# A change to a kernel

A Trainium2 kernel in raw Bass. Each change is traced through the code before it is run; then its result is given, and at the end why.

## The inputs

From the reference program:

~~~python
kernel_name = 'mk_lm_tower_d2_tok_ids512_r4_e5d470'
~~~

The reference program's inputs, by name, type and shape:

~~~text
x: int32 [128, 128]
L0_tok_conv_w: float32 [128, 8000, 3]
L0_attn_Wq: float32 [128, 128]
L0_attn_Wk: float32 [128, 128]
L0_attn_Wv: float32 [128, 128]
L0_attn_gn_weight: float32 [128]
L0_attn_gn_bias: float32 [128]
L0_ffn_gate_w: float32 [128, 8]
L0_ffn_gate_b: float32 [8]
L0_ffn_w1: float32 [8, 128, 512]
L0_ffn_b1: float32 [8, 512]
L0_ffn_w2: float32 [8, 512, 128]
L0_ffn_b2: float32 [8, 128]
L1_attn_wq: complex64 [8, 16, 16]
L1_attn_wk: complex64 [8, 16, 16]
L1_attn_wv: complex64 [8, 16, 16]
L1_attn_w1: complex64 [128, 128]
L1_attn_w2: complex64 [128, 128]
L1_attn_gn_scale: float32 [128]
L1_attn_gn_bias: float32 [128]
L1_ffn_gfc1_w: float32 [128, 128]
L1_ffn_gfc1_b: float32 [128]
L1_ffn_gfc2_w: float32 [8, 128]
L1_ffn_gfc2_b: float32 [8]
L1_ffn_W1: float32 [512, 128]
L1_ffn_b1: float32 [512]
L1_ffn_W2: float32 [128, 512]
L1_ffn_b2: float32 [128]
L1_ffn_ln_g: float32 [128]
L1_ffn_ln_b: float32 [128]
L1_ffn_tv_W1: float32 [8, 512, 128]
L1_ffn_tv_b1: float32 [8, 512]
L1_ffn_tv_W2: float32 [8, 128, 512]
L1_ffn_tv_b2: float32 [8, 128]
L1_ffn_tv_ln_g: float32 [8, 128]
L1_ffn_tv_ln_b: float32 [8, 128]
~~~

## The kernel

This version passes the check below. Parts that the changes do not touch are left out, as marked.

~~~python
from contextlib import ExitStack
import numpy as np
import concourse.bass as bass
from concourse import mybir
ALU = mybir.AluOpType
ACT = mybir.ActivationFunctionType
AX = mybir.AxisListType
F32 = mybir.dt.float32
I32 = mybir.dt.int32
U32 = mybir.dt.uint32
P = 128
T = 128
D = 128
NB = 128
GB = 4
GT = GB * T
NG = NB // GB
# ... lines 18 to 27 left out
SLOTS = (2 * NB * T) // TILE + E - 1
# ... lines 29 to 35 left out
class Group:
    def __init__(self, n, par, turn):
        self.n, self.par, self.turn = n, par, turn
    def is_past(self, m):
        return not isinstance(self.n, int) or self.n >= m
    def after(self):
        return Group(self.n + 1, 1 - self.par, self.turn + self.par)
    def before(self):
        return Group(self.n - 1, 1 - self.par, self.turn - (1 - self.par))
HEAD = 4
def run_groups(eng, step, tail=2):
    for n in range(HEAD):
        step(Group(n, n % 2, n // 2), "first" if n == 0 else "middle")
    with eng.Fori(0, (NG - HEAD - tail) // 2) as j:
        step(Group(j * 2 + HEAD, 0, j + HEAD // 2), "middle")
        step(Group(j * 2 + HEAD + 1, 1, j + HEAD // 2), "middle")
    for n in range(NG - tail, NG):
        step(Group(n, n % 2, n // 2), {NG - 1: "last", NG - 2: "last but one"}.get(n, "near the end"))
def over(ap, shape):
    return ap.to_broadcast(shape)
def retention_phase(nc, h_all, w_all, pos_all, counts, sent_d, ids_d, table_d, wq_d, wqs_d, wkkv_d,
                    gn_w_d, gn_b_d, tabs_d, tabs_c_d, gate_w_d, gate_c_d):
    with ExitStack() as ctx:
# ... lines 59 to 75 left out
        shift_dn, shift_up, ident, earlier, ones = (tabs_c[:, i * P:(i + 1) * P] for i in range(5))
# ... lines 77 to 86 left out
        both = sb("both", [P, GB, E])
# ... lines 88 to 108 left out
        taken = sb("taken", [P, GB + 1, E])
        spot = sb("place", [P, GB, E])
# ... lines 111 to 130 left out
        ids_ready = sem("ids_ready")
        tok_made = sem("tok_made")
        h_ready = sem("h_ready")
# ... lines 134 to 163 left out
        fin_done = sem("fin_done")
        mid_stats = sem("mid_stats")
# ... lines 166 to 175 left out
        top_ready = sem("top_ready")
        index_ready = sem("index_ready")
        chosen_step = sem("chosen_step")
# ... lines 179 to 181 left out
        placed = sem("placed")
# ... lines 183 to 204 left out
        def _(pool):
            def take_ids(g):
                if g.is_past(2):
                    pool.wait_ge(h_ready, g.n - 1)
                pool.tensor_copy(cur_ids[:, g.par * GB:(g.par + 1) * GB],
                                 ids[:, bass.ds(g.n * GB, GB)]).then_inc(ids_ready, 1)
            def gather(g):
                p = g.par
                for b in range(GB):
                    pool.indirect_dma_start(
                        out=rows[:, p, b, :], out_offset=None, in_=table_d,
                        in_offset=bass.IndirectOffsetOnAxis(ap=cur_ids[:, p * GB + b:p * GB + b + 1], axis=0),
                    ).then_inc(gathered[p], 16)
            def scatter(g):
                pool.wait_ge(placed, g.n + 1)
# ... lines 220 to 226 left out
            def k_sum(g):
                pool.wait_ge(krot_ready, g.n * GB + GB)
                if g.is_past(1):
                    pool.wait_ge(kcen_ready, g.n)
                pool.tensor_tensor(kx[:], k_parts[:, :, 0:D], k_parts[:, :, D:2 * D], ALU.add).then_inc(kx_ready, 1)
            def q_sum(g):
                pool.wait_ge(qrot_ready, g.n * 2 + 2)
                if g.is_past(1):
                    pool.wait_ge(q_ready, g.n)
                pool.tensor_tensor(qx[:], qa[:], qb[:], ALU.add).then_inc(qx_ready, 1)
            def k_square(g):
                pool.wait_ge(kcen_ready, g.n + 1)
                pool.tensor_tensor(ksq[:], kcen[:], kcen[:], ALU.mult).then_inc(ksq_ready, 1)
            pool.memset(eps[:], EPS).then_inc(consts, 1)
            pool.memset(vpad[:], 0.0).then_inc(consts, 1)
            pool.wait_ge(loaded, 16 * LOADS)
            g0, g1 = Group(0, 0, 0), Group(1, 1, 0)
            take_ids(g0)
            take_ids(g1)
            pool.wait_ge(ids_ready, 2)
            gather(g0)
            gather(g1)
            q_sum(g0)
            k_sum(g0)
            k_square(g0)
            for n in (2, 3):
                g = Group(n, n % 2, n // 2)
                take_ids(g)
                pool.wait_ge(ids_ready, n + 1)
                gather(g)
# ... lines 257 to 274 stand in the diff
            for i in range(2):
                pool.wait_ge(scattered[i], (NG // 2) * (2 * GB) * 16)
        @block.tensor
        def _(pe):
            def tok(g):
                pe.wait_ge(gathered[g.par], g.turn * (16 * GB) + 16 * GB)
                if g.is_past(1):
                    pe.wait_ge(xT_ready, g.n)
                nc.tensor.matmul(x_bank[:], shift_dn, rows[:, g.par, :, 0:D], start=True, stop=False)
                nc.tensor.matmul(x_bank[:], shift_up, rows[:, g.par, :, 2 * D:3 * D],
                                 start=False, stop=True).then_inc(tok_made, 1)
            def turn_x(g):
                pe.wait_ge(xn_ready, g.n + 1)
                for b in range(GB):
                    m = nc.tensor.transpose(x_bank[:, b * T:(b + 1) * T], xn[:, b, :], ident)
                m.then_inc(x_turned, 1)
            def q_proj(g, i):
                if i == 0:
                    pe.wait_ge(xT_ready, g.n + 1)
                    if g.is_past(1):
                        pe.wait_ge(kT_ready, g.n)
                elif g.is_past(1):
                    pe.wait_ge(v_ready, g.n * GB)
                nc.tensor.matmul(k_bank[i][:], (wq, wqs)[i][:], xT[:, g.par, :], start=True,
                                 stop=True).then_inc(q_full, 1)
# ... lines 300 to 306 left out
            def turn_k(g):
                pe.wait_ge(kn_ready, g.n + 1)
                pe.wait_ge(v_ready, g.n * GB + 3)
                for b in range(GB):
                    m = nc.tensor.transpose(k_bank[0][:, b * T:(b + 1) * T], kn[:, b, :], ident)
                m.then_inc(k_turned, 1)
            def scores(g, u):
                bp, r = u // 4, u % 4
                if u == 0:
                    pe.wait_ge(q_ready, g.n + 1)
                    pe.wait_ge(kT_ready, g.n + 1)
                if u >= 3 or g.is_past(1):
                    pe.wait_ge(mask_done, g.n * 8 + (bank_user(u) + 1))
                rr = slice(32 * r, 32 * r + 32)
                for i in range(2):
                    b = 2 * bp + i
                    m = nc.tensor.matmul(score_bank[u % 3][:, i * 256:(i + 1) * 256], kT[rr, g.par, b, :],
                                         qeo[rr, g.par, b, :, :], start=True, stop=True)
                m.then_inc(scored, 1)
            def pv(g, u):
                bp, r = u // 4, u % 4
                if u == 0:
                    pe.wait_ge(v_ready, g.n * GB + GB)
                    if g.is_past(1):
                        pe.wait_ge(outT_ready, g.n)
                pe.wait_ge(mask_done, g.n * 8 + (u + 1))
                for i in range(2):
                    b = 2 * bp + i
                    for a in range(2):
                        m = nc.tensor.matmul(
                            out_bank[32 * r:32 * r + 32, b * T:(b + 1) * T],
                            vpad[:, g.par, b, r, 2 * a:2 * a + 2, :], masked[:, u % 4, i, a, :],
                            start=(a == 0), stop=(a == 1))
# ... lines 340 to 349 stand in the diff
                    m = nc.tensor.transpose(route_bank[:, b * T:(b + 1) * T], xn_mid[:, g.par, b, :], ident)
                m.then_inc(mid_turned, 1)
            def gate(g):
                pe.wait_ge(mid_xT, g.n + 1)
                for b in range(GB):
                    m = nc.tensor.matmul(route_bank[:, b * E:(b + 1) * E], xT_mid[:, b * T:(b + 1) * T],
                                         gate_w[:], start=True, stop=True)
# ... lines 357 to 365 stand in the diff
                for b in range(GB):
                    m = nc.tensor.transpose(route_bank[:, b * T:(b + 1) * T], outT[:, b * T:(b + 1) * T], ident)
                m.then_inc(out_turned, 1)
            def rank_tokens(g):
                pe.wait_ge(counted, g.n * GB + GB)
                pe.wait_ge(lg_ready, g.n + 1)
                nc.tensor.matmul(route_bank[:, 0:GB * E], earlier, both[:], start=True, stop=False)
                nc.tensor.matmul(route_bank[:, 0:GB * E], ones, taken[:, 0:GB, :],
                                 start=False, stop=True).then_inc(ranked, 1)
            def step(g, place):
                nxt = None if place == "last" else g.after()
# ... lines 377 to 429 stand in the diff
            pe.wait_ge(loaded, 16 * LOADS)
            pe.wait_ge(consts, 2)
            g0, g1 = Group(0, 0, 0), Group(1, 1, 0)
            tok(g0)
            turn_x(g0)
            q_proj(g0, 0)
            q_proj(g0, 1)
            for b in range(GB):
                kkv(g0, b)
            turn_k(g0)
            tok(g1)
            turn_x(g1)
            run_groups(pe, step)
        @block.scalar
        def _(act):
            def x_copy(g):
                act.wait_ge(x_turned, g.n + 1)
                if g.is_past(2):
                    act.wait_ge(outT_ready, g.n - 1)
                nc.scalar.activation(xT[:, g.par, :], x_bank[:], ACT.Copy).then_inc(xT_ready, 1)
            def v_copy(g, b):
                act.wait_ge(krot_ready, g.n * GB + (b + 1))
                nc.scalar.activation(
                    vpad[:, g.par, b, :, 0:4:3, :],
                    k_bank[b % 2][:, 2 * D:3 * D].rearrange("p (r a i) -> p r a i", r=4, a=2), ACT.Copy,
                ).then_inc(v_ready, 1)
# ... lines 456 to 458 left out
            def normalise(g):
                act.wait_ge(shift_ready, g.n + 1)
                if g.is_past(1):
                    act.wait_ge(x_turned, g.n)
                for b in range(GB):
                    s = nc.scalar.activation(xn[:, b, :], h_all[:, bass.ds(g.n * GB + b, 1), :], ACT.Identity,
                                             scale=rstd[:, b:b + 1], bias=shift[:, b:b + 1])
                s.then_inc(xn_ready, 1)
# ... lines 467 to 474 left out
            def mid_ln_std(g):
                act.wait_ge(mid_mv, g.n + 1)
                nc.scalar.activation(std_mid[:], mv_mid[:, :, 1], ACT.Sqrt, bias=eps[:, 0:1]).then_inc(mid_std, 1)
            def mid_copy(g):
                act.wait_ge(mid_turned, g.n + 1)
                nc.scalar.activation(xT_mid[:], route_bank[:], ACT.Copy).then_inc(mid_xT, 1)
            def gate_keep(g):
                act.wait_ge(top_ready, g.n + 1)
                at = bass.ds(g.n * GB, GB)
                nc.scalar.activation(lg_all[:, at, :], lg[:], ACT.Copy)
                nc.scalar.activation(top_all[:, at, :], top[:, :, 0:2], ACT.Copy).then_inc(kept, 1)
            def k_std(g):
                act.wait_ge(kvs_ready, g.n + 1)
                nc.scalar.activation(kstd[:], kvs[:], ACT.Sqrt, scale=1.0 / DH,
                                     bias=eps[:, 0:1]).then_inc(kstd_ready, 1)
            def q_sigmoid(g):
                act.wait_ge(qx_ready, g.n + 1)
                nc.scalar.activation(qsig[:], qx[:], ACT.Sigmoid).then_inc(qsig_ready, 1)
            def k_copy(g):
                act.wait_ge(k_turned, g.n + 1)
                nc.scalar.activation(kT[:, g.par, :, :], k_bank[0][:].rearrange("p (b t) -> p b t", b=GB),
                                     ACT.Identity, scale=gn_w[:, 0:1], bias=gn_b[:, 0:1]).then_inc(kT_ready, 1)
            def step(g, place):
                nxt = None if place == "last" else g.after()
                ahead = None if place in ("last", "last but one") else nxt.after()
                prev = None if place == "first" else g.before()
# ... lines 501 to 536 stand in the diff
            ln_std(g0)
            normalise(g0)
            x_copy(g0)
            q_sigmoid(g0)
            for b in range(GB):
                v_copy(g0, b)
            k_std(g0)
            k_copy(g0)
            ln_std(g1)
            normalise(g1)
            run_groups(act, step)
            act.wait_ge(weights_step, 2)
            nc.scalar.activation(lg_all[:], lg_all[:], ACT.Exp).then_inc(weights_step, 1)
            nc.scalar.activation(top_all[:, :, 1], top_all[:, :, 1], ACT.Exp).then_inc(weights_step, 1)
            act.wait_ge(weights_step, 7)
            for k, sign in ((0, -1.0), (1, 1.0)):
                nc.scalar.activation(w_all[:, :, k], share[:], ACT.Sigmoid, scale=sign).then_inc(weights_step, 1)
        @block.vector
        def _(dve):
            v = nc.vector
            def heads(x):
                return x.rearrange("p b (h i) -> p (b h) i", h=HEADS)
            def of_group(g):
                return bass.ds(g.n * GB, GB)
            def mask(g, u):
                dve.wait_ge(scored, g.n * 8 + (u + 1))
                if u >= 4 or g.is_past(1):
                    dve.wait_ge(pv_done, g.n * 8 + (u - 3))
                v.tensor_tensor(
                    masked[:, u % 4, :, :, :].rearrange("p i a t -> p (i a) t"),
                    score_bank[u % 3][:].rearrange("p (x t) -> p x t", t=T),
                    over(decay.unsqueeze(1), [P, 4, T]), ALU.mult).then_inc(mask_done, 1)
            def h_sum(g):
                dve.wait_ge(tok_made, g.n + 1)
                v.tensor_tensor(h_all[:, of_group(g), :], x_bank[:].rearrange("p (b d) -> p b d", b=GB),
                                rows[:, g.par, :, D:2 * D], ALU.add).then_inc(h_ready, 1)
# ... lines 573 to 586 left out
            def k_rotate(g, b):
                dve.wait_ge(k_full, g.n * GB + (b + 1))
                if b == 0 and g.is_past(1):
                    dve.wait_ge(kx_ready, g.n)
                v.tensor_tensor(k_parts[:, b, :], k_bank[b % 2][:, 0:2 * D], tabs[:, 0:2, :].rearrange("p a d -> p (a d)"),
                                ALU.mult).then_inc(krot_ready, 1)
            def q_rotate(g, i):
                dve.wait_ge(q_full, g.n * 2 + (i + 1))
                if i == 0 and g.is_past(1):
                    dve.wait_ge(qx_ready, g.n)
                v.tensor_tensor(
                    (qa, qb)[i][:].rearrange("p (b t) -> p b t", b=GB), k_bank[i][:].rearrange("p (b t) -> p b t", b=GB),
                    over((cos_c, sin_c)[i].unsqueeze(1), [P, GB, T]), ALU.mult).then_inc(qrot_ready, 1)
            def k_center(g):
                dve.wait_ge(kx_ready, g.n + 1)
                v.tensor_reduce(ksum[:], heads(kx[:]), AX.X, ALU.add).then_inc(ksum_ready, 1)
                dve.wait_ge(ksum_ready, g.n + 1)
                v.scalar_tensor_tensor(
                    out=heads(kcen[:]), in0=over(ksum[:].unsqueeze(2), [P, GB * HEADS, DH]), scalar=-1.0 / DH,
                    in1=heads(kx[:]), op0=ALU.mult, op1=ALU.add).then_inc(kcen_ready, 1)
            def k_var(g):
                dve.wait_ge(ksq_ready, g.n + 1)
                v.tensor_reduce(kvs[:], heads(ksq[:]), AX.X, ALU.add).then_inc(kvs_ready, 1)
            def k_scale(g):
                dve.wait_ge(kstd_ready, g.n + 1)
                v.reciprocal(krs[:], kstd[:]).then_inc(krs_ready, 1)
                dve.wait_ge(krs_ready, g.n + 1)
                if g.is_past(1):
                    dve.wait_ge(kT_ready, g.n)
                v.tensor_tensor(heads(kn[:]), heads(kcen[:]), over(krs[:].unsqueeze(2), [P, GB * HEADS, DH]),
                                ALU.mult).then_inc(kn_ready, 1)
            def q_silu(g):
                dve.wait_ge(qsig_ready, g.n + 1)
                for a, m in ((0, even_mask), (1, odd_mask)):
                    s = v.scalar_tensor_tensor(
                        out=qeo[:, g.par, :, a, :], in0=qx[:].rearrange("p (b t) -> p b t", b=GB), scalar=m,
                        in1=qsig[:].rearrange("p (b t) -> p b t", b=GB), op0=ALU.mult, op1=ALU.mult)
                s.then_inc(q_ready, 1)
            def add_x(g):
                dve.wait_ge(pv_done, g.n * 8 + 8)
                v.tensor_tensor(outT[:], out_bank[:], xT[:, g.par, :], ALU.add).then_inc(outT_ready, 1)
            def finish(g):
                dve.wait_ge(out_turned, g.n + 1)
                v.scalar_tensor_tensor(out=h_all[:, of_group(g), :], in0=route_bank[:].rearrange("p (b d) -> p b d", b=GB),
                                       scalar=0.0, in1=h_all[:, of_group(g), :],
                                       op0=ALU.max, op1=ALU.add).then_inc(fin_done, 1)
            def mid_ln_stats(g):
                for b in range(GB):
                    s = v.bn_stats(stats_mid[:, b, :], h_all[:, bass.ds(g.n * GB + b, 1), :])
                s.then_inc(mid_stats, 1)
            def mid_mean_var(g):
                for b in range(GB):
                    s = v.bn_aggr(mv_mid[:, b, :], stats_mid[:, b, :])
                s.then_inc(mid_mv, 1)
            def mid_ln_scale(g):
                dve.wait_ge(mid_std, g.n + 1)
                v.reciprocal(rstd_mid[:], std_mid[:]).then_inc(mid_rstd, 1)
                dve.wait_ge(mid_rstd, g.n + 1)
                v.scalar_tensor_tensor(out=shift_mid[:], in0=mv_mid[:, :, 0], scalar=-1.0, in1=rstd_mid[:],
                                       op0=ALU.mult, op1=ALU.mult).then_inc(mid_shift, 1)
            def gate_sum(g):
                dve.wait_ge(gated, g.n + 1)
                if g.is_past(1):
# ... lines 650 to 656 stand in the diff
                s.then_inc(top_ready, 1)
            def find_index(g):
                for b in range(GB):
                    s = v.max_index(index[:, b, :], top[:, b, :], lg[:, b, :])
                s.then_inc(index_ready, 1)
# ... lines 662 to 676 stand in the diff
            def place_tokens(g):
                dve.wait_ge(ranked, g.n + 1)
                v.tensor_tensor(spot[:], route_bank[:, 0:GB * E].rearrange("p (b e) -> p b e", b=GB), region,
                                ALU.add).then_inc(place_step, 1)
                dve.wait_ge(place_step, g.n * 3 + 1)
                for k in range(2):
                    s = v.tensor_tensor(picked[:, :, k, :], spot[:], one_hot[:, :, k, :], ALU.mult)
                s.then_inc(place_step, 1)
                dve.wait_ge(place_step, g.n * 3 + 2)
                v.tensor_reduce(pos_f[:], picked[:], AX.X, ALU.add).then_inc(place_step, 1)
                dve.wait_ge(place_step, g.n * 3 + 3)
                if g.is_past(2):
                    dve.wait_ge(pos_kept, g.n - 1)
                    dve.wait_ge(scattered[g.par], g.turn * (2 * GB * 16))
                v.tensor_copy(pos_cur[:, g.par, :, :], pos_f[:]).then_inc(placed, 1)
            def step(g, place):
                nxt = None if place == "last" else g.after()
# ... lines 694 to 777 stand in the diff
                    mid_ln_stats(g)
# ... lines 779 to 784 stand in the diff
            dve.wait_ge(loaded, 16 * LOADS)
            dve.wait_ge(consts, 2)
            v.memset(taken[:], 0.0).then_inc(consts, 1)
            dve.wait_ge(consts, 3)
            g0, g1 = Group(0, 0, 0), Group(1, 1, 0)
            h_sum(g0)
            dve.wait_ge(h_ready, 1)
            ln_stats(g0)
            dve.wait_ge(stats_ready, 1)
            mean_var(g0)
            ln_scale(g0)
            q_rotate(g0, 0)
            q_rotate(g0, 1)
            for b in range(GB):
                k_rotate(g0, b)
            q_silu(g0)
            k_center(g0)
            k_var(g0)
            k_scale(g0)
            h_sum(g1)
            dve.wait_ge(h_ready, 2)
            ln_stats(g1)
            dve.wait_ge(stats_ready, 2)
            mean_var(g1)
            ln_scale(g1)
            run_groups(dve, step)
            dve.wait_ge(kept, NG)
# ... lines 812 to 821 left out
def experts_phase(nc, pos_all, counts, sent_d, done_d, pack_d, slot_d, ident_d):
    with ExitStack() as ctx:
# ... lines 824 to 838 left out
        before = sb("before", [P, SLOTS, E])
# ... lines 840 to 875 left out
        def run_slots(eng, step):
            step(Group(0, 0, 0), "first")
            step(Group(1, 1, 0), "middle")
            with eng.Fori(0, (SLOTS - 3) // 2) as j:
                step(Group(j * 2 + 2, 0, j + 1), "middle")
                step(Group(j * 2 + 3, 1, j + 1), "middle")
            step(Group(SLOTS - 1, 0, (SLOTS - 1) // 2), "last")
# ... lines 883 to 925 left out
        def _(pe):
# ... lines 927 to 956 left out
            def step(s, place):
                up(s)
                if place != "first":
                    turn_back(s.before())
                if place != "last":
                    turn_x(s.after())
                down(s)
                if place == "last":
# ... lines 965 to 988 left out
        def _(dve):
# ... lines 990 to 1005 left out
            then(v.tensor_tensor(before[:], behind[:], over(tiles[:].unsqueeze(1), [P, SLOTS, E]), ALU.mult))
            then(v.tensor_reduce(start_f[:], before[:], AX.X, ALU.add))
# ... lines 1008 to 1032 left out
            def step(s, place):
                relu(s, 1)
                relu(s, 3)
                if place != "first":
                    y_copy(s.before())
                if place != "last":
                    x_copy(s.after())
                if place == "last":
# ... lines 1041 to 1063 left out
def complex_retention_phase(nc, h_all, w_all, pos_all, done_d, wqk_d, wv_d, w1_d, w2_d, gn_d, decay_d, ident_d):
    with ExitStack() as ctx:
# ... lines 1066 to 1111 left out
        h_ready = sem("h_ready")
# ... lines 1113 to 1151 left out
        def _(pool):
            def take_pos(g):
                if g.is_past(2):
                    pool.wait_ge(h_ready, g.n - 1)
                pool.tensor_copy(cur_pos[:, g.par, :, :], pos_all[:, bass.ds(g.n * GB, GB), :]).then_inc(pos_ready, 1)
            def gather(g):
                for b in range(GB):
                    for k in range(2):
                        pool.indirect_dma_start(
                            out=rows[:, g.par, b, k, :], out_offset=None, in_=done_d,
                            in_offset=bass.IndirectOffsetOnAxis(ap=cur_pos[:, g.par, b, k:k + 1], axis=0),
                        ).then_inc(gathered[g.par], 16)
# ... lines 1164 to 1171 left out
            gather(Group(0, 0, 0))
            gather(Group(1, 1, 0))
            def step(g, place):
                if place not in ("last", "last but one"):
                    take_pos(g.after().after())
                    pool.wait_ge(pos_ready, g.n + 3)
                if place != "first":
                    y_square(g.before())
                if place not in ("last", "last but one"):
                    gather(g.after().after())
                if place == "last":
# ... lines 1183 to 1186 left out
        def _(pe):
# ... lines 1188 to 1204 left out
            def gate(g):
                pe.wait_ge(proj_ready, g.n * 6 + 5)
                nc.tensor.matmul(work[1][:], w1[:], xT[:], start=True, stop=True).then_inc(work_full[1], 1)
# ... lines 1208 to 1216 left out
            def light(g, i):
                if i == X_STEP:
                    turn_x(g)
                elif i < GATE_STEP:
                    project(g, i - PROJ_STEP)
                elif i == GATE_STEP:
                    gate(g)
                else:
                    v_proj(g, i - V_STEP)
            def scores(g, u):
                b, r = u // 4, u % 4
                if u == 0:
                    pe.wait_ge(proj_ready, g.n * 6 + 6)
                if u >= 4 or g.is_past(1):
                    pe.wait_ge(mask_done, g.n * UNITS + (u - 3))
                rr = slice(32 * r, 32 * r + 32)
                for a in range(2):
                    m = nc.tensor.matmul(score_bank[r][:, a * 256:(a + 1) * 256], kT[rr, g.par, a, b, :],
                                         q2[rr, g.par, a, b, :, :], start=True, stop=True)
                m.then_inc(scored, 1)
            def pv(g, u):
# ... lines 1238 to 1250 left out
            def turn_out(g):
                pe.wait_ge(outT_ready, g.n + 1)
                if g.is_past(1):
                    pe.wait_ge(h_done, g.n)
                for b in range(GB):
                    m = nc.tensor.transpose(post_bank[:, b * T:(b + 1) * T], outT[:, b * T:(b + 1) * T], ident[:])
                m.then_inc(y_turned, 1)
# ... lines 1258 to 1268 left out
            def step(g, place):
                nxt = None if place == "last" else g.after()
                for u in range(UNITS):
                    scores(g, u)
                    if u:
                        pv(g, u - 1)
                    if place != "first":
                        if u == 1:
                            turn_out(g.before())
                        if u == 6:
                            turn_yn(g.before())
                        if u == 10:
                            project_out(g.before())
                    if nxt and 4 <= u < 14:
                        light(nxt, u - 4)
                pv(g, UNITS - 1)
                if place == "last":
                    turn_out(g)
# ... lines 1287 to 1295 left out
        def _(act):
# ... lines 1297 to 1311 left out
            def v_copy(g, i):
                act.wait_ge(work_full[i], uses(g, V_STEP + i) + 1)
                src = work[i][:].rearrange("p (b c h i) -> p b c h i", b=2, c=2, h=HEADS)
                for c in range(2):
                    nc.scalar.activation(vpad[:, g.par, c, 2 * i:2 * i + 2, :, 0:DH], src[:, :, c, :, :],
                                         ACT.Copy).then_inc(v_ready, 1)
# ... lines 1318 to 1330 left out
            def step(g, place):
                nxt = None if place == "last" else g.after()
                if place != "first":
                    out_copy(g.before())
                if nxt:
                    ln_std(nxt)
                if place != "first":
                    y_std(g.before())
# ... lines 1339 to 1342 left out
                if place != "first":
                    yn_copy(g.before())
                if nxt:
# ... lines 1346 to 1348 left out
                    v_copy(nxt, 0)
                    v_copy(nxt, 1)
                if place == "last":
# ... lines 1352 to 1362 left out
            v_copy(g0, 0)
            v_copy(g0, 1)
            run_groups(act, step)
        @block.vector
        def _(dve):
            v = nc.vector
            def combine(g):
# ... lines 1370 to 1382 left out
                s.then_inc(h_ready, 1)
# ... lines 1384 to 1391 left out
            def normalise(g):
                dve.wait_ge(std_ready, g.n + 1)
                v.reciprocal(rstd[:], std[:]).then_inc(rstd_ready, 1)
                dve.wait_ge(rstd_ready, g.n + 1)
                if g.is_past(1):
                    dve.wait_ge(xT_ready, g.n)
                for b in range(GB):
                    s = v.tensor_scalar(xn[:, b, :], h_all[:, bass.ds(g.n * GB + b, 1), :], mv[:, b, 0:1],
                                        rstd[:, b:b + 1], ALU.subtract, ALU.mult)
                s.then_inc(xn_ready, 1)
# ... lines 1402 to 1404 left out
            def mask(g, u):
                r = u % 4
                dve.wait_ge(scored, g.n * UNITS + (u + 1))
                if u >= 4 or g.is_past(1):
                    dve.wait_ge(pv_done, g.n * UNITS + (u - 3))
                v.tensor_tensor(masked[:, r, :, :, :], score_bank[r][:].rearrange("p (a c t) -> p a c t", a=2, c=2),
                                over(decay[:, 2 * r:2 * r + 2, :].unsqueeze(2), [P, 2, 2, T]),
                                ALU.mult).then_inc(mask_done, 1)
# ... lines 1413 to 1438 left out
            def step(g, place):
                nxt = None if place == "last" else g.after()
                for u in range(UNITS):
                    if u == 1 and nxt:
                        dve.wait_ge(h_ready, nxt.n + 1)
                    if u == 2 and nxt:
                        dve.wait_ge(stats_ready, nxt.n + 1)
                    mask(g, u)
                    if nxt:
# ... lines 1448 to 1453 left out
                        if u == 3:
                            normalise(nxt)
                        if u == 12:
                            gate_silu(nxt)
                    if place != "first":
                        if u == 2:
                            y_center(g.before())
                        if u == 4:
                            y_var(g.before())
                        if u == 5:
                            y_scale(g.before())
                        if u == 9:
                            gated(g.before())
                        if u == 12:
                            h_add(g.before())
                if place == "last":
# ... lines 1470 to 1482 left out
            dve.wait_ge(h_ready, 1)
# ... lines 1484 to 1486 left out
            normalise(g0)
# ... lines 1488 to 1512 left out
def merged_phase(nc, h_all, out_d, tv_d, rows9_d, coef_d, gfc1_d, gfc1_b_d, gfc2_d, gfc2_b_d, diag_d, ident_d):
    with ExitStack() as ctx:
# ... lines 1515 to 1596 left out
        def run_passes(eng, step):
            step(Group(0, 0, 0), "first")
            with eng.Fori(0, (PASSES - 2) // 2) as j:
                step(Group(j * 2 + 1, 1, j), "middle")
                step(Group(j * 2 + 2, 0, j + 1), "middle")
            step(Group(PASSES - 1, 1, PASSES // 2 - 1), "last")
        block = ctx.enter_context(nc.Block())
        @block.sync
        def _(sp):
# ... lines 1606 to 1614 left out
            sp.wait_ge(stored, 16 * NG)
        @block.gpsimd
        def _(pool):
# ... lines 1618 to 1638 left out
            def step(q, place):
# ... lines 1640 to 1646 left out
                if place != "last":
                    spread_g(q.after())
# ... lines 1649 to 1656 left out
        def _(pe):
# ... lines 1658 to 1664 left out
            def gate_hidden(q, i):
# ... lines 1666 to 1668 left out
                elif q.is_past(1):
# ... lines 1670 to 1722 left out
            def step(q, place):
                nxt = None if place == "last" else q.after()
# ... lines 1725 to 1750 left out
        def _(act):
# ... lines 1752 to 1789 left out
            def step(q, place):
                nxt = None if place == "last" else q.after()
                for n in range(FILLS):
                    keep(q, n)
                    if place != "first" and n == 3:
                        r_deviation(q.before(), PG - 1)
# ... lines 1796 to 1809 left out
                if place == "last":
# ... lines 1811 to 1825 left out
        def _(dve):
# ... lines 1827 to 1892 left out
            def step(q, place):
                nxt = None if place == "last" else q.after()
                for n in range(FILLS):
                    if place != "first" and n == 2:
                        dve.wait_ge(r_stats_ready, q.n * PG)
                    keep(q, n)
                    if place != "first" and n == 1:
                        residual(q.before(), PG - 1)
                    if place != "first" and n == 2:
                        r_mean_var(q.before(), PG - 1)
                    if place != "first" and n == 4:
                        r_normalise(q.before(), PG - 1)
# ... lines 1905 to 1920 left out
                if place == "last":
                    residual(q, PG - 1)
                    dve.wait_ge(r_stats_ready, NG)
# ... lines 1924 to 1967 left out
def build(nc, a, out):
# ... lines 1969 to 1971 left out
    with ExitStack() as ctx:
        h_all = ctx.enter_context(nc.sbuf_tensor("h_all", [P, NB, D], F32))
        with ExitStack() as routed:
            w_all = routed.enter_context(nc.sbuf_tensor("w_all", [P, NB, 2], F32))
            pos_all = routed.enter_context(nc.sbuf_tensor("pos_all", [P, NB, 2], U32))
            counts = routed.enter_context(nc.sbuf_tensor("counts", [P, E], F32))
# ... lines 1978 to 2025 left out
~~~

## The check

Each version is built for the chip and then run in the instruction-level simulator with its race detector on. The run must end, and the outputs must be finite and agree with the reference within bounds. A version can fail by a data race, a semaphore race, a deadlock, NaN or inf, wrong values, a read of memory that it has not written, or a refusal by the build. The simulator fills memory that was never written with NaN and refuses most reads of bytes that still belong to an earlier tile.

## Change 1, to the kernel above

~~~diff
--- before.py
+++ after.py
@@ -257,18 +257,16 @@
             def step(g, place):
                 if place != "last":
                     q_sum(g.after())
+                    k_sum(g.after())
+                    k_square(g.after())
+                fetched = g.after().after().after().after() if place in ("first", "middle") else None
+                if fetched:
+                    take_ids(fetched)
+                    pool.wait_ge(ids_ready, fetched.n + 1)
                 if g.is_past(3):
                     scatter(g.before().before().before())
-                if place != "last":
-                    k_sum(g.after())
-                ahead = g.after().after().after().after() if place in ("first", "middle") else None
-                if ahead:
-                    take_ids(ahead)
-                    pool.wait_ge(ids_ready, ahead.n + 1)
-                if place != "last":
-                    k_square(g.after())
-                if ahead:
-                    gather(ahead)
+                if fetched:
+                    gather(fetched)
             run_groups(pool, step, tail=4)
             for n in range(NG - 3, NG):
                 scatter(Group(n, n % 2, n // 2))
@@ -340,10 +338,8 @@
                 m.then_inc(pv_done, 1)
             def turn_mid(g):
                 pe.wait_ge(mid_xn, g.n + 1)
-                if isinstance(g.n, int) and g.n == NG - 1:
+                if isinstance(g.n, int) and g.n >= NG - 2:
                     pe.wait_ge(fin_done, NG)
-                elif isinstance(g.n, int) and g.n == NG - 2:
-                    pe.wait_ge(placed, NG - 2)
                 else:
                     pe.wait_ge(fin_done, g.n + 2)
                 for b in range(GB):
@@ -357,9 +353,7 @@
                 m.then_inc(gated, 1)
             def turn_out(g):
                 pe.wait_ge(outT_ready, g.n + 1)
-                if isinstance(g.n, int) and g.n == NG - 1:
-                    pe.wait_ge(placed, NG - 1)
-                elif g.is_past(2):
+                if g.is_past(2):
                     pe.wait_ge(placed, g.n - 1)
                 elif g.is_past(1):
                     pe.wait_ge(fin_done, g.n)
@@ -377,53 +371,53 @@
                 ahead = None if place in ("last", "last but one") else nxt.after()
                 prev = None if place == "first" else g.before()
                 routed = g.before().before() if g.is_past(2) else None
+                chosen = routed.before() if g.is_past(3) else None
                 scores(g, 0)
                 scores(g, 1)
-                scores(g, 2)
-                if prev:
-                    turn_out(prev)
-                pv(g, 0)
                 if nxt:
                     q_proj(nxt, 0)
                     q_proj(nxt, 1)
-                scores(g, 3)
-                pv(g, 1)
-                if ahead:
-                    tok(ahead)
-                if routed:
-                    turn_mid(routed)
-                scores(g, 4)
-                pv(g, 2)
+                scores(g, 2)
+                pv(g, 0)
                 if nxt:
                     kkv(nxt, 0)
                     kkv(nxt, 1)
-                if routed:
-                    gate(routed)
-                scores(g, 5)
-                pv(g, 3)
+                if chosen:
+                    rank_tokens(chosen)
+                scores(g, 3)
+                pv(g, 1)
                 if nxt:
                     kkv(nxt, 2)
                     kkv(nxt, 3)
+                if prev:
+                    turn_out(prev)
+                if ahead:
+                    tok(ahead)
+                scores(g, 4)
+                pv(g, 2)
+                if routed:
+                    turn_mid(routed)
+                scores(g, 5)
+                pv(g, 3)
+                if routed:
+                    gate(routed)
                 scores(g, 6)
                 pv(g, 4)
                 scores(g, 7)
                 pv(g, 5)
+                if nxt:
+                    turn_k(nxt)
+                pv(g, 6)
                 if ahead:
                     turn_x(ahead)
-                pv(g, 6)
-                if routed:
-                    rank_tokens(routed)
-                if nxt:
-                    turn_k(nxt)
                 pv(g, 7)
                 if place == "last":
-                    turn_mid(prev)
-                    gate(prev)
-                    rank_tokens(prev)
+                    rank_tokens(routed)
                     turn_out(g)
-                    turn_mid(g)
-                    gate(g)
-                    rank_tokens(g)
+                    for left in (prev, g):
+                        turn_mid(left)
+                        gate(left)
+                        rank_tokens(left)
                     pe.wait_ge(placed, NG)
                     nc.tensor.matmul(route_bank[:, 0:E], ones, taken[:, GB, :],
                                      start=True, stop=True).then_inc(ranked, 1)
@@ -501,36 +495,31 @@
                 routed = g.before().before() if g.is_past(2) else None
                 if nxt:
                     x_copy(nxt)
-                if nxt:
+                    for b in range(GB):
+                        v_copy(nxt, b)
                     q_sigmoid(nxt)
                 if routed:
                     mid_copy(routed)
                 if nxt:
-                    v_copy(nxt, 0)
-                    v_copy(nxt, 1)
+                    k_std(nxt)
+                if prev:
+                    mid_ln_std(prev)
                 if ahead:
                     ln_std(ahead)
-                if prev:
-                    mid_ln_std(prev)
+                if nxt:
+                    k_copy(nxt)
+                if ahead:
+                    normalise(ahead)
                 if routed:
                     gate_keep(routed)
-                if nxt:
-                    v_copy(nxt, 2)
-                    v_copy(nxt, 3)
-                if ahead:
-                    normalise(ahead)
-                if nxt:
-                    k_std(nxt)
-                    k_copy(nxt)
                 if prev:
                     mid_normalise(prev)
                 if place == "last":
-                    mid_copy(prev)
-                    gate_keep(prev)
                     mid_ln_std(g)
                     mid_normalise(g)
-                    mid_copy(g)
-                    gate_keep(g)
+                    for left in (prev, g):
+                        mid_copy(left)
+                        gate_keep(left)
             act.wait_ge(loaded, 16 * LOADS)
             act.wait_ge(consts, 2)
             g0, g1 = Group(0, 0, 0), Group(1, 1, 0)
@@ -650,7 +639,6 @@
                     dve.wait_ge(kept, g.n)
                 v.tensor_tensor(lg[:], route_bank[:, 0:GB * E].rearrange("p (b e) -> p b e", b=GB), gate_b,
                                 ALU.add).then_inc(lg_ready, 1)
-                v.tensor_copy(taken[:, 0, :], taken[:, GB, :])
             def find_top(g):
                 for b in range(GB):
                     s = v.max(top[:, b, :], lg[:, b, :])
@@ -662,15 +650,16 @@
             def choose(g):
                 dve.wait_ge(index_ready, g.n + 1)
                 v.tensor_copy(index_f[:], index[:, :, 0:2]).then_inc(chosen_step, 1)
-                dve.wait_ge(chosen_step, g.n * 3 + 1)
+                dve.wait_ge(chosen_step, g.n * 4 + 1)
                 for k in range(2):
                     s = v.tensor_tensor(one_hot[:, :, k, :], expert, over(index_f[:, :, k:k + 1], [P, GB, E]),
                                         ALU.is_equal)
                 s.then_inc(chosen_step, 1)
-                dve.wait_ge(chosen_step, g.n * 3 + 2)
+                dve.wait_ge(chosen_step, g.n * 4 + 2)
                 v.tensor_tensor(both[:], one_hot[:, :, 0, :], one_hot[:, :, 1, :], ALU.add).then_inc(chosen_step, 1)
             def count(g):
-                dve.wait_ge(chosen_step, g.n * 3 + 3)
+                v.tensor_copy(taken[:, 0, :], taken[:, GB, :]).then_inc(chosen_step, 1)
+                dve.wait_ge(chosen_step, g.n * 4 + 4)
                 for b in range(GB):
                     v.tensor_tensor(taken[:, b + 1, :], taken[:, b, :], both[:, b, :], ALU.add).then_inc(counted, 1)
                     dve.wait_ge(counted, g.n * GB + (b + 1))
@@ -694,84 +683,86 @@
                 ahead = None if place in ("last", "last but one") else nxt.after()
                 prev = None if place == "first" else g.before()
                 routed = g.before().before() if g.is_past(2) else None
+                chosen = routed.before() if g.is_past(3) else None
                 if prev:
                     add_x(prev)
                 mask(g, 0)
-                if g.is_past(3):
-                    place_tokens(g.before().before().before())
+                if chosen:
+                    choose(chosen)
                 mask(g, 1)
+                if nxt:
+                    q_rotate(nxt, 0)
+                if chosen:
+                    count(chosen)
+                if nxt:
+                    q_rotate(nxt, 1)
+                mask(g, 2)
+                if nxt:
+                    k_rotate(nxt, 0)
+                    k_rotate(nxt, 1)
+                mask(g, 3)
+                if chosen:
+                    place_tokens(chosen)
+                if nxt:
+                    k_rotate(nxt, 2)
+                    k_rotate(nxt, 3)
                 if prev:
                     finish(prev)
+                if nxt:
+                    q_silu(nxt)
+                if prev:
                     dve.wait_ge(fin_done, g.n)
-                mask(g, 2)
+                mask(g, 4)
+                if nxt:
+                    k_center(nxt)
+                if ahead:
+                    h_sum(ahead)
                 if prev:
                     mid_ln_stats(prev)
+                    dve.wait_ge(mid_stats, g.n)
+                if ahead:
+                    dve.wait_ge(h_ready, ahead.n + 1)
+                mask(g, 5)
                 if nxt:
-                    q_rotate(nxt, 0)
-                    q_rotate(nxt, 1)
-                if prev:
-                    dve.wait_ge(mid_stats, g.n)
-                mask(g, 3)
+                    k_var(nxt)
                 if prev:
                     mid_mean_var(prev)
                 if ahead:
-                    h_sum(ahead)
-                if nxt:
-                    q_silu(nxt)
-                if ahead:
-                    dve.wait_ge(h_ready, ahead.n + 1)
-                mask(g, 4)
-                if ahead:
                     ln_stats(ahead)
-                if nxt:
-                    k_rotate(nxt, 0)
-                    k_rotate(nxt, 1)
                 if routed:
                     gate_sum(routed)
                 if ahead:
                     dve.wait_ge(stats_ready, ahead.n + 1)
                 if routed:
                     dve.wait_ge(lg_ready, routed.n + 1)
-                mask(g, 5)
+                mask(g, 6)
                 if ahead:
                     mean_var(ahead)
+                if nxt:
+                    k_scale(nxt)
                 if routed:
                     find_top(routed)
-                if nxt:
-                    k_rotate(nxt, 2)
-                    k_rotate(nxt, 3)
+                    dve.wait_ge(top_ready, routed.n + 1)
+                mask(g, 7)
+                if routed:
+                    find_index(routed)
                 if ahead:
                     ln_scale(ahead)
-                if routed:
-                    dve.wait_ge(top_ready, routed.n + 1)
-                mask(g, 6)
-                if routed:
-                    find_index(routed)
                 if prev:
                     mid_ln_scale(prev)
-                if nxt:
-                    k_center(nxt)
-                if routed:
-                    choose(routed)
-                mask(g, 7)
-                if nxt:
-                    k_var(nxt)
-                if routed:
-                    count(routed)
-                if nxt:
-                    k_scale(nxt)
                 if place == "last":
+                    def rank(g):
+                        choose(g)
+                        count(g)
+                        place_tokens(g)
                     def route(g):
                         gate_sum(g)
                         dve.wait_ge(lg_ready, g.n + 1)
                         find_top(g)
                         dve.wait_ge(top_ready, g.n + 1)
                         find_index(g)
-                        choose(g)
-                        count(g)
-                        place_tokens(g)
-                    place_tokens(routed)
-                    route(prev)
+                        rank(g)
+                    rank(routed)
                     add_x(g)
                     finish(g)
                     dve.wait_ge(fin_done, NG)
@@ -779,6 +770,7 @@
                     dve.wait_ge(mid_stats, NG)
                     mid_mean_var(g)
                     mid_ln_scale(g)
+                    route(prev)
                     route(g)
                     dve.wait_ge(ranked, NG + 1)
                     v.tensor_copy(counts[:], route_bank[:, 0:E]).then_inc(consts, 1)
~~~

### Trace

1. Hunks in order.
- Pool `step`: `k_sum` and `k_square` move up; `take_ids(fetched)` goes ahead of `scatter`. Touches kx, ksq, cur_ids, rows, ids_ready.
- PE `turn_mid`: for n >= NG-2 the wait is now `fin_done, NG`; the `placed, NG - 2` arm goes.
- PE `turn_out`: the `placed, NG - 1` arm for the last group goes.
- PE `step`: `rank_tokens` now serves `chosen` = g-3; q_proj, kkv, turn_out, turn_mid, gate and turn_k move; the last-group tail is rewritten. Touches route_bank, k_bank, x_bank.
- ACT `step`: reordered, with a new tail.
- DVE: the `taken[:, 0, :]` copy moves from `gate_sum` to `count`; `chosen_step` has 4 counts a group.
- DVE `step`: choose, count and place_tokens run for g-3; a new tail with `rank` and `route`.

2. Pool. NG is 128/4 = 32. At g=0, fetched is 4, and `take_ids` waits `h_ready, 3`, meaning h_sum(2), which DVE runs in its step 0 after mask 4. Could `k_square(1)` block pool before that? It needs kcen_ready 2 from `k_center(1)`, which DVE issues just before `h_sum(ahead)` and which needs only kx_ready from the earlier `k_sum`. At g=10, `scatter(7)` waits placed 8, given by place_tokens(7) in DVE step 10; that waits on scattered for group 5, issued in pool step 8. No cycle here.

3. chosen_step. Does 4n match? For n=0: the index copy gives 1, the one_hot pair 2, both 3, the taken copy 4. `count` waits 4n+4 = 4. For n=1 the values are 5, 6, 7, 8. It matches. The copy reads taken[GB], written under `counted`, which DVE waited for in the preceding count. It overwrites taken[0], read by the previous rank_tokens; place_tokens of that group waited `ranked` earlier on DVE, so the read has ended. The same wait protects `both`.

4. Steady PE against DVE and ACT, g=10. PE: scores 0 and 1, q_proj(11), scores 2, pv 0, kkv 0 and 1, rank(7). rank(7) needs counted 32, produced on DVE after mask 1 and q_rotate(11,0); both have their inputs from PE already. scores 3 onward follows; kkv 2 and 3 feed the k_rotates after mask 3 and place_tokens(7). turn_out(9) waits placed 8, which is place_tokens(7), ahead of finish(9) on DVE. scores 4 follows turn_out and tok(12); DVE needs it only at mask 4, after finish. turn_mid(8) waits mid_xn 9, from ACT step 9. gate(8) waits mid_copy(8), which on ACT follows four v_copies and q_sigmoid; those need the k_rotates and q_rotates before mask 4. k_std follows k_var after mask 5; k_scale follows mask 6; turn_k follows pv 5. turn_x(12) follows ln_scale after mask 7. No circular wait shows in the printed lines.

5. route_bank in steady state. Users at g=10: rank(7), turn_out(9), turn_mid(8), gate(8). rank(7) comes after gate(7), whose reader gate_sum(7) is covered by `lg_ready, g.n + 1`. turn_out(9) waits placed 8, the read of rank(7). turn_mid(8) waits fin_done 10, finish(9), the read of turn_out(9). gate(8) waits mid_xT 9, the read by mid_copy(8). Every pair closes. First trips: at g=2, turn_out(1) waits fin_done 1 and the bank's last use was turn_out(0). At g=3, rank(0) then turn_out(2) with placed 1. Closed.

6. route_bank in the last step, g=31, routed=29, prev=30. In the main body rank(28), turn_out(30) with placed 29, turn_mid(29) with fin_done 31, and gate(29) all close as in step 5. In the tail, `rank_tokens(routed)` = rank(29) waits lg_ready 30; `turn_out(g)` = turn_out(31) is past 2 and waits placed 30, the read of rank(29). Then the loop `for left in (prev, g)`.
left=30: turn_mid waits fin_done 32, so finish(31) has read the bank; gate(30) waits mid_xT 31; rank(30) waits counted 124 and lg_ready 31. All close.
left=31: turn_mid(31) waits `mid_xn, 32` and `fin_done, NG` = 32. Does either imply that place_tokens(30) has read rank(30)'s result?

7. fin_done 32 was already met for left=30, by `finish(g)` on DVE, which precedes `route(prev)`. mid_xn 32 comes from ACT's `mid_normalise(g)`, ahead of its `for left` loop; its input is `mid_ln_scale(g)` on DVE, also ahead of `route(prev)`. So both waits hold before place_tokens(30) can start. place_tokens(30) starts only after `dve.wait_ge(ranked, g.n + 1)`, the increment of rank(30), and reads `route_bank[:, 0:GB * E]`. PE issues turn_mid(31)'s four transposes into the same bank straight after that matmul, with nothing in between waiting for `placed` 31. Transpose b=0 writes columns 0 to 127, from the start of the region DVE is reading.

8. Could another wait intervene? The next PE wait touching placed is `pe.wait_ge(placed, NG)` after both trips, too late. gate(31) waits mid_xT, also after the transposes. In the old order turn_out(31) stood between rank(30) and turn_mid(31) and held `placed, NG - 1`; both the position and that arm are gone. The Trainium skill's PSUM page says a TensorE write and a VectorE read on one bank and quadrant at the same time raise a collision and are not arbitrated. The pair is unordered.

9. Other tail uses. xT_mid: mid_copy(31) waits mid_turned 32, which on PE follows gate(30); the tensor engine page says matmuls complete in program order, so the read is past. lg: gate_sum(31) waits kept 31, from gate_keep(30). The closing ones matmul waits placed 32. These close.

10. Forecast: groups 0 to 30 of the main loop look ordered and free of a cycle, and the operands are legal moves of old ones. The tail write of turn_mid(31) into route_bank against the read in place_tokens(30) has no ordering on any schedule, so the race detector should report it before wrong positions reach an output.

Verdict before the run: it fails with a data race (chance of passing: 4 in 100).

### Result

The version failed with a data race.

~~~text
PsumBankConflict: PSUM bank conflict (core 0): DVE READ(a_bank4) and the earlier PE WRITE(a_bank4) both use PSUM bank 4, partitions 0-31, and nothing orders them: the earlier instruction is PE instruction #2490 and engine DVE is only synchronized with PE instructions through #2486.
Prior Instruction I-1660 :  PE Matmult out=[dt.float32@a_bank4_set+384:[[512, 128], [1, 128]]] in=[dt.float32@a_tabs_c_set+256:[[642, 128], [1, 128]], dt.float32@a_xn_mid_set+896:[[1024, 128], [1, 128]]] start_tensor_calc=True stop_tensor_calc=True is_transpose=True tile_size=(128, 128) tile_position=(0, 0)  update:S[a_mid_turned]++1
Current Instruction I-3410 : DVE TensorTensor wait:S[a_ranked]>=31 out=[dt.float32@a_place_set:[[32, 128], [1, 32]]] in=[dt.float32@a_bank4_set:[[512, 128], [1, 32]], dt.float32@a_gate_c_set+64:[[96, 128], [1, 32]]] op=AluOpType.add  update:S[a_place_step]++1
~~~

## Trying a fix

Steps 6 to 8 found this. The DVE read waiting `ranked` 31 is `place_tokens(30)`; PE #2490 is the fourth transpose of `turn_mid(31)`, and #2486, where DVE's knowledge ends, is `rank_tokens(30)`. `turn_mid(31)` must wait for `placed` 31.

~~~diff
--- before.py
+++ after.py
@@ -339,5 +339,7 @@
             def turn_mid(g):
                 pe.wait_ge(mid_xn, g.n + 1)
-                if isinstance(g.n, int) and g.n >= NG - 2:
+                if isinstance(g.n, int) and g.n == NG - 1:
+                    pe.wait_ge(placed, NG - 1)
+                elif isinstance(g.n, int) and g.n == NG - 2:
                     pe.wait_ge(fin_done, NG)
                 else:
~~~

`placed` reaches 31 only after `place_tokens(30)` has read the bank, so the four transposes follow it. Its DVE instruction comes after `finish(31)`, so `fin_done` 32 is implied. No cycle should arise: `place_tokens(30)` needs `rank_tokens(30)`, already issued, and the scatter of group 28, issued in Pool's last step. `turn_mid(30)` keeps `fin_done` 32. The remaining risk is a second fault in the new tail or in left-out lines; the printed pairs there look closed. Chance of passing: 89 in 100.

The patched version passed the check.

The run confirms the cure: the pair is ordered and no second fault showed in the simulator; the patched version was not run on a chip. `place_tokens(30)` also waits `pos_kept` 29, whose increment stands in left-out lines; the run showed no deadlock there. The patch also holds group 31's transposes behind the rest of `place_tokens(30)`, which does not touch the bank. The cause's "must wait for `placed` 31" is too strong: `place_step` 91, the increment of the add that reads the bank, would also order it, and earlier.

## Why change 1 failed

The rule that decides the case is in the message: two engines' accesses to one PSUM bank and quadrant need an order, whichever columns they use. The Trainium skill's PSUM page adds that the chip does not arbitrate and that wrong data is likely. On hardware the read would be at risk where the transposes overlap it (not run).

The trace in hindsight. Steps 7 and 8 decided it. The message's instruction is the fourth transpose, while step 7 stressed b = 0; all four follow the same matmul with no wait for `placed` 31 between. Recounted, `chosen_step` 4n + 4, `counted` 32 and 124, `placed` 29 and 30, and `fin_done` 31 and 32 hold.

The patched version, which differs from the failing one only in the wait of `turn_mid`, supports steps 2 to 6 and 9: no deadlock, and `taken` and `route_bank` ordered elsewhere, as far as the simulator shows. Step 4 limited its claim to printed lines, since `kkv` is left out.

To carry over. When work is reordered and a wait for a shared PSUM bank's reader moves or goes, check for every pair of neighbouring users on different engines whether the later is still ordered after the earlier, directly or through other waits; a count reached earlier, like `fin_done` 32 here, covers only what is ordered before its increment.
